# A change to a kernel

A Trainium2 kernel in raw Bass. Each change is traced through the code before it is run; then its result is given, and at the end why.

## The inputs

The reference program's inputs, by name, type and shape:

~~~text
L0_attn_x: float32 [2, 2048, 128]
L0_attn_W_in: float32 [642, 128]
L0_attn_conv_w: float32 [384, 1, 4]
L0_attn_conv_b: float32 [384]
L0_attn_A_log: float32 [2]
L0_attn_dt_bias: float32 [2]
L0_attn_D_skip: float32 [2]
L0_attn_W_out: float32 [128, 256]
L0_ffn_w_gate: float32 [128, 8]
L0_ffn_w_noise: float32 [128, 8]
L0_ffn_Wd: float32 [8, 128, 64]
L0_ffn_bd: float32 [8, 64]
L0_ffn_Wu: float32 [8, 64, 128]
L0_ffn_bu: float32 [8, 128]
L1_attn_W_q: float32 [128, 128]
L1_ffn_router_w: float32 [8, 128]
L1_ffn_w1: float32 [8, 512, 128]
L1_ffn_b1: float32 [8, 512]
L1_ffn_w2: float32 [8, 128, 512]
L1_ffn_b2: float32 [8, 128]
~~~

## The kernel

This version passes the check below. Parts that the changes do not touch are left out, as marked.

~~~python
from contextlib import ExitStack
import concourse.bass as bass
from concourse import mybir
F32 = mybir.dt.float32
F32R = mybir.dt.float32r
I32 = mybir.dt.int32
U32 = mybir.dt.uint32
ALU = mybir.AluOpType
ACT = mybir.ActivationFunctionType
AX = mybir.AxisListType
P = 128
TILE = 512
CH = TILE // P
NT = 8
NB = 2
NCHUNK = NT * CH
H = 2
N = 64
TAPS = 4
HIST = TAPS - 1
NE = 8
M0 = 4
FT = 4
EPS = 1e-5
SERIES = 9
T = NT // NB * TILE
TC = T // P
BLK = 512
NCAP = T // BLK
NBK = 2 * T // BLK + NE - 1
BIAS = FT + 1
ROW = P + 2
NROW = NE * NCAP + NBK - NE
C_ID, C_TRI, C_ONE, C_REV = 0, P, 2 * P, 3 * P
# ... lines 35 to 40 left out
class Steps:
    def __init__(self, sem, per):
        self.sem, self.per = sem, per
# ... lines 44 to 48 left out
    def wait(self, eng, back=0):
        eng.wait_ge(self.sem, self.base + self.k - back)
# ... lines 51 to 54 left out
    def end(self):
        assert self.k == self.per, (self.sem, self.k, self.per)
def weave(*parts):
    parts = list(parts)
    while parts:
        for p in list(parts):
            if next(p, parts) is parts:
                parts.remove(p)
def advance(part, n):
    for _ in range(n):
        next(part, None)
# ... lines 66 to 96 left out
POOL_ROUND = (
# ... lines 98 to 101 left out
    (),
    ((MOE, 11, 3), (SSD, 5, 1), (FRONT, 4, 0)),
    ((SSD, 6, 1), (FRONT, 5, 0)),
# ... lines 105 to 113 stand in the diff
        if i == 0:
            after_first()
def in_round(table, i, b, stages):
# ... lines 117 to 125 left out
def build_kernel(nc, x, xT, W_inT, conv_w, conv_b, A_log, dt_bias, D_skip, W_outT, w_gate, WdT, bd,
                 Wu, bu, Wq, router_wT, w1T, w2T, bias, const, sel, pad, out, wd, xs_d, ys_d):
    ctx = ExitStack()
    with ctx:
        def sb(name, shape, dt=F32):
            return ctx.enter_context(nc.sbuf_tensor(name, shape, dt))
        def bank(name):
            return ctx.enter_context(nc.psum_tensor(name, [P, 512], F32))
        def sem(name):
            return ctx.enter_context(nc.semaphore(name))
# ... lines 136 to 140 left out
        small_sb = sb("small_sb", [P, 3, H])
        Wout_sb = sb("Wout_sb", [P, H, P])
# ... lines 143 to 150 left out
        ident = const_sb[:, C_ID:C_ID + P]
# ... lines 152 to 176 left out
        BC = [sb(f"BC{b}", [P, TILE]) for b in range(NB)]
        xs = [sb(f"xs{b}", [P, H, TILE]) for b in range(NB)]
        z2 = [sb(f"z2{b}", [P, H, TILE]) for b in range(NB)]
# ... lines 180 to 182 left out
        E = sb("E", [P, H, CH, P])
        Cs = sb("Cs", [N, H, TILE])
        xdt = sb("xdt", [P, H, CH, P])
# ... lines 186 to 191 left out
        x1 = [sb(f"x1{b}", [P, CH, P]) for b in range(NB)]
        x1T = sb("x1T", [P, TILE])
        x1T_hi, x1T_lo = sb("x1T_hi", [P, TILE], F32R), sb("x1T_lo", [P, TILE], F32R)
        h0 = sb("h0", [P, M0, TILE])
# ... lines 196 to 201 left out
        stats = {k: (sb(f"bn{k}", [P, CH, 6]), sb(f"mv{k}", [P, CH, 2]), sb(f"rstd{k}", [P, CH]))
                 for k in ("ln1", "ln2", "ln4")}
        shift = {k: sb(f"shift{k}", [P, CH]) for k in ("ln1", "ln2", "ln4")}
# ... lines 205 to 223 left out
        pos = [sb(f"pos{b}", [P, 2, TC], U32) for b in range(NB)]
# ... lines 225 to 230 left out
        kb = [sb(f"kb{b}", [P, NBK]) for b in range(NB)]
        bmul = sb("bmul", [P, NBK, BIAS, NE])
        bsel = [sb(f"bsel{b}", [P, NBK, BIAS]) for b in range(NB)]
# ... lines 234 to 249 stand in the diff
        LATE = NT - 2
        s_first = sem("s_first")
        s_in0 = sem("s_in0")
# ... lines 253 to 276 left out
        s_state = Steps(sem("s_state"), 1 + CH * H)
        s_yd, s_yg = sem("s_yd"), sem("s_yg")
        s_ln = {k: (Steps(sem(f"s_{k}"), (2 * CH if k == "ln4" else 1) + CH + (CH - 1)),
                    sem(f"s_{k}v"), sem(f"s_{k}r")) for k in ("ln1", "ln2", "ln4")}
        s_norm = {k: sem(f"s_{k}n") for k in ("ln1", "ln2", "ln4")}
# ... lines 282 to 289 left out
        s_x2T, s_G = sem("s_x2T"), sem("s_G")
# ... lines 291 to 303 left out
        s_did0, s_did = sem("s_did0"), sem("s_did")
        s_xt, s_xehi, s_xelo = sem("s_xt"), sem("s_xehi"), sem("s_xelo")
        s_up, s_relu, s_hhi, s_hlo, s_down = (sem(n) for n in
# ... lines 307 to 314 stand in the diff
            pe.matmul(dst, a_hi, b_hi, start=start, stop=False)
            pe.matmul(dst, a_hi, b_lo, start=False, stop=False)
            return pe.matmul(dst, a_lo, b_hi, start=False, stop=stop)
        @block.sync
        def _(sp_):
# ... lines 320 to 337 left out
            def tile(t, b):
# ... lines 339 to 347 left out
                if t >= 1:
                    sp_.wait_ge(s_ln["ln1"][0].sem, s_ln["ln1"][0].per * (t - 1) + 1)
                sp_.dma_start(x_sb[:], x[:, CH * t:CH * (t + 1), :]).then_inc(s_x, 16)
            for t in range(NT):
                tile(t, t % NB)
                lo, hi = t % 4 * NROW // 4 * BLK, (t % 4 + 1) * NROW // 4 * BLK
# ... lines 354 to 371 stand in the diff
                              wd[bass.ds(e, 1), :, :].rearrange("o p q -> (o p) q")).then_inc(s_stage[n % 2], 16)
            def back(u):
                b, i = divmod(u, NT // NB)
# ... lines 375 to 401 stand in the diff
            bn, mv, _ = stats[k]
            if t >= 1:
                dve.wait_ge(s_ln[k][2], 4 * t)
# ... lines 405 to 409 left out
            for c in range(CH):
                st.wait(dve, back=CH - 1)
                ins = nc.vector.bn_aggr(mv[:, c, :], bn[:, c, :])
                if c == CH - 1:
                    ins.then_inc(s_ln[k][1], 1)
# ... lines 415 to 418 left out
        def ln_pool(pool, k, t):
            bn, mv, rstd = stats[k]
            L, r, per = nc.gpsimd, s_ln[k][2], 4
            pool.wait_ge(s_ln[k][1], t + 1)
            if t >= 1:
                pool.wait_ge(s_norm[k], t)
            L.tensor_scalar(rstd[:], mv[:, :, 1], EPS, None, ALU.add).then_inc(r, 1)
            L.tensor_scalar(shift[k][:], mv[:, :, 0], -1.0, None, ALU.mult).then_inc(r, 1)
            pool.wait_ge(r, per * t + 1)
            L.tensor_tensor(rstd[:], rstd[:], half[:], ALU.pow).then_inc(r, 1)
            pool.wait_ge(r, per * t + 3)
            L.tensor_tensor(shift[k][:], shift[k][:], rstd[:], ALU.mult).then_inc(r, 1)
        def ln_act(act, k, t, x):
            act.wait_ge(s_ln[k][2], 4 * (t + 1))
            for c in range(CH):
                ins = nc.scalar.activation(x[:, c, :], x[:, c, :], ACT.Identity,
                                           scale=stats[k][2][:, c:c + 1], bias=shift[k][:, c:c + 1])
            ins.then_inc(s_norm[k], 1)
# ... lines 437 to 484 left out
        def router_act(act, t):
            act.wait_ge(s_ra.sem, s_ra.per * t + 12)
# ... lines 487 to 587 left out
        def sorter_act(act, b):
            act.wait_ge(s_rb.sem, s_rb.per * b + R_EXP2)
            nc.scalar.activation(e2[:], dd[:], ACT.Exp).then_inc(s_rbexp, 1)
            act.wait_ge(s_rb.sem, s_rb.per * b + R_GZ)
            nc.scalar.activation(gz[:], gz[:], ACT.Exp).then_inc(s_rbexp, 1)
        @block.tensor
        def _(pe):
# ... lines 595 to 608 left out
            def ssd(t, b, k):
                if k < H:
# ... lines 611 to 616 left out
                    for c in range(CH):
                        mm = pe.transpose(ps4[3][:, c, :], xs[b][:, h, c * P:(c + 1) * P], ident)
                    mm.then_inc(s_ssd, 1)
# ... lines 620 to 623 left out
                    else:
                        if t >= 3:
                            pe.wait_ge(s_G, t - 2)
                        if t >= 1:
                            pe.wait_ge(s_state.sem, s_state.per * t)
                    pe.matmul(ps[(2, 5)[h]][:, :], ones, dAU[:, h, :, :], start=True, stop=True
                              ).then_inc(s_ssd, 1)
                elif k == 2:
                    pe.wait_ge(s_xdt, 2 * t + 2)
                    for c in range(CH):
                        mm = pe.transpose(ps4[3][:, c, 0:N], BC[b][0:N, c * P:(c + 1) * P],
                                          ident[0:N, 0:N])
                    mm.then_inc(s_ssd, 1)
                    pe.wait_ge(s_C0, 16 * (t + 1))
                    if t >= 1:
                        pe.wait_ge(s_ln["ln1"][0].sem, s_ln["ln1"][0].per * (t - 1) + LN_RES)
                    for c in range(CH):
                        q = slice(c * P, (c + 1) * P)
                        mm = pe.matmul(ps4[4][:, c, :], BC[b][0:N, q], C0[b][:, q], start=True, stop=True)
                    mm.then_inc(s_ssd, 1)
                elif k < 5:
# ... lines 645 to 648 left out
                    else:
                        pe.wait_ge(s_state.sem, s_state.per * t + 1 + CH)
                    for c in range(CH):
                        mm = pe.matmul(ps4[2][0:N, c, :], Bw[:, h, c, :], xdt[:, h, c, :],
                                       start=True, stop=True)
                    mm.then_inc(s_ssd, 1)
                elif k < 7:
# ... lines 656 to 658 left out
                    pe.wait_ge(s_state.sem, s_state.per * t + 1 + CH * (h + 1))
                    if h == 1:
                        pe.wait_ge(s_yd, 2 * t + 1)
                    else:
                        if t >= 1:
                            pe.wait_ge(s_yd, 2 * t)
                        if t >= 2:
                            pe.wait_ge(s_ln["ln2"][0].sem, s_ln["ln2"][0].per * (t - 2) + LN_RES)
# ... lines 667 to 669 left out
                    for c in range(CH):
                        mm = pe.matmul(ps4[5][:, c, :], state[:, h, c, :], Cs[:, h, c * P:(c + 1) * P],
                                       start=False, stop=c == CH - 1, skip_group_check=True)
                    mm.then_inc(s_ssd, 1)
                elif k == 7:
                    pe.wait_ge(s_yg, 2 * t + 2)
                    pe.wait_ge(s_M, 2 * t + 2)
                    if t >= 2:
                        pe.wait_ge(s_x2T, t - 1)
                    for c in range(CH):
                        for h in range(H):
                            mm = pe.matmul(ps4[4][:, c, :], yg[b][:, h, c * P:(c + 1) * P],
                                           Wout_sb[:, h, :], start=h == 0, stop=h == 1)
                    mm.then_inc(s_scan, 1)
            A, B, A4, B4 = ps[6], ps[7], ps4[6], ps4[7]
            def moe(t, b, k):
                if k == 1:
# ... lines 687 to 689 left out
                    for c in range(CH):
                        mm = pe.transpose(A4[:, c, :], x1[b][:, c, :], ident)
                    mm.then_inc(s_moe, 1)
                elif k == 2:
# ... lines 694 to 696 left out
                    for c in range(CH):
                        mm = pe.matmul(B[:, c * NE:(c + 1) * NE], x1T[:, c * P:(c + 1) * P], wgate_sb[:],
                                       start=True, stop=True)
                    mm.then_inc(s_moe, 1)
# ... lines 701 to 712 left out
                elif k == 6:
                    pe.wait_ge(s_ra.sem, s_ra.per * (t + 1))
                    pe.wait_ge(s_moeA, 6 * t + A_H2)
                    for c in range(CH):
                        mm = pe.transpose(A4[0:2 * NE, c, :], g16[:, c, :].bitcast(F32), ident)
                    mm.then_inc(s_moe, 1)
# ... lines 719 to 726 left out
                elif k in (9, 10):
# ... lines 728 to 730 left out
                    if t > LATE:
                        pe.wait_ge(s_x2T, t)
                    for c in (0, 1) if k == 9 else (2, 3):
# ... lines 734 to 737 left out
                        mm = pe.matmul(ps4[5][:, c, :], gT[:, q], bu_r[:, 1, :], start=False, stop=True)
                    if k == 10:
                        mm.then_inc(s_moeO, 1)
            def tail(t, b, k):
                if k == 1:
                    pe.wait_ge(s_norm["ln2"], t + 1)
                    pe.wait_ge(s_ln["ln1"][0].sem, s_ln["ln1"][0].per * min(t + 2, NT))
                    pe.wait_ge(s_M, 2 * min(t + 3, NT))
                    pe.wait_ge(s_state.sem, s_state.per * min(t + 3, NT))
                    if t < LATE:
                        for c in range(CH):
                            mm = pe.transpose(ps4[4][:, c, :], x2[:, c, :], ident)
                        mm.then_inc(s_tail, 1)
                    for c in range(CH):
                        mm = pe.matmul(ps[2 if t < LATE else 5][:, 0:P], x2[:, c, :], x2[:, c, :], start=c == 0,
                                       stop=c == CH - 1)
                    mm.then_inc(s_tail, 1)
                    if t >= LATE:
                        pe.wait_ge(s_G, t + 1)
                        for c in range(CH):
                            mm = pe.transpose(ps4[5][:, c, :], x2[:, c, :], ident)
                        mm.then_inc(s_tail, 1)
            def attention(b, bank, part):
                if part == 0:
                    pe.wait_ge(s_G, NT // NB * (b + 1))
                    pe.wait_ge(s_x2T, NT // NB * (b + 1))
# ... lines 764 to 774 left out
            def half(g, bank, lag):
                b, i = divmod(g, TC // 2)
# ... lines 777 to 780 left out
                for k in range(2):
                    c = 2 * i + k
                    u = NT // NB * b + c // CH
                    mm = pe.matmul(bank[:, k * (P + NE):(k + 1) * (P + NE)],
                                   x2T[:, u, (c % CH) * P:(c % CH + 1) * P], KR[b][:], start=True, stop=True)
                mm.then_inc(s_pre, 1)
            def ranks(b, bank):
                pe.wait_ge(s_rb.sem, s_rb.per * b + R_SUM)
# ... lines 789 to 795 left out
            def turn_x(n):
                pe.wait_ge(s_xg[n % 2], 16 * (n // 2 + 1))
                if n == 0:
                    pe.wait_ge(s_x2T, LATE)
                    pe.wait_ge(s_ln["ln1"][0].sem, s_ln["ln1"][0].per * NT)
# ... lines 801 to 821 stand in the diff
                if f == 0:
                    pe.wait_ge(s_xehi, n + 1)
                    pe.wait_ge(s_xelo, n + 1)
                    pe.wait_ge(s_stage[n % 2], 16 * (n // 2 + 1))
                if q == 0:
                    pe.wait_ge(s_rb.sem, s_rb.per)
                    pe.wait_ge(s_Bw, 2 * NT)
                if q >= RU:
                    pe.wait_ge(s_hhi, q + 1 - RU)
                r, st = slice(f * P, (f + 1) * P), stage[n % 2]
                mm3(pe, ps[up_bank[q % RU]][:, :], st[:, 0, r], st[:, 1, r], xe_hi[n % 2], xe_lo[n % 2]
                    ).then_inc(s_up, 1)
            def down(q):
                n, f = divmod(q, FT)
                pe.wait_ge(s_hhi, q + 1)
                if f == 0:
                    if n == 0:
                        pe.wait_ge(s_G, LATE)
                        pe.wait_ge(s_state.sem, s_state.per * NT)
# ... lines 841 to 844 left out
                r, st, i, dst = slice(f * P, (f + 1) * P), stage[n % 2], q % RH, ps[down_bank[n % 2]][:, :]
                pe.matmul(dst, st[:, 2, r], h1_hi[i], start=f == 0, stop=False)
# ... lines 847 to 864 stand in the diff
                    if q == QA + 1:
                        attention(1, ps[7], 1)
# ... lines 867 to 879 stand in the diff
                if i == NT and g < 4:
                    for k in (0, 1):
# ... lines 882 to 889 stand in the diff
                        f(*a)
                    ahead(i, g)
            def time_steps():
                pe.wait_ge(s_in0, 16 * 6)
                for n in range(NCHUNK):
                    mm = pe.matmul(ps[7][:, n * H:(n + 1) * H], xT_sb[:, n // CH, (n % CH) * P:(n % CH + 1) * P],
                                   Win_sb[:, 640:642], start=True, stop=True)
                mm.then_inc(s_p0["pe"], 1)
# ... lines 898 to 901 left out
                pe.matmul(ps[6][:, 0:H * NCHUNK], tri, flat, start=True, stop=True)
                pe.matmul(ps[5][:, 0:H * NCHUNK], ones, flat, start=True, stop=True).then_inc(s_p0["pe"], 1)
                pe.wait_ge(s_p0["act"], 4)
# ... lines 905 to 911 stand in the diff
            def split(t, b, k):
                if t == 1 and k == 0:
# ... lines 914 to 918 left out
                if t >= 1:
                    act.wait_ge(s_tap.sem, s_tap.per * t)
# ... lines 921 to 923 left out
            def front(t, b, k):
# ... lines 925 to 931 left out
                elif k < 5:
# ... lines 933 to 935 left out
                    S.activation(z2[b][:, k - 3, :], ps[(b + k) % 2][:, :], ACT.Tanh, scale=0.5
# ... lines 937 to 942 left out
                if 2 <= k < 5:
                    i = k - 2
                    act.wait_ge(s_tap.sem, s_tap.per * t + (TAPS - 1) * (i + 1))
# ... lines 946 to 957 left out
            def ssd(t, b, k):
                if k < H:
# ... lines 960 to 970 left out
                    S.activation(E[:, k, :, :], E[:, k, :, :], ACT.Exp, scale=-1.0).then_inc(s_exp, 1)
            A, B = ps[6], ps[7]
# ... lines 973 to 994 left out
            def tail(t, b, k):
                if k == 0:
                    ln_act(act, "ln2", t, x2)
                else:
                    act.wait_ge(s_tail, 2 * t + (1 if t < LATE else 2))
                    S.activation(x2T[:, t, :], ps[4 if t < LATE else 5][:, :], ACT.Copy).then_inc(s_x2T, 1)
# ... lines 1001 to 1007 left out
            def norm(g):
                b, i = divmod(g, TC // 2)
                act.wait_ge(s_ln3r, 4 * (g + 1))
                act.wait_ge(s_pev, g + 1)
                for k in range(2):
                    at = slice(2 * g + k, 2 * g + k + 1)
                    ins = S.activation(x3[b][:, 2 * i + k, 0:P], xp[:, g % 4, k, 0:P], ACT.Identity,
                                       scale=rstd3[:, at], bias=shift3[:, at])
                ins.then_inc(s_ln3n, 1)
            def split_x(n):
                act.wait_ge(s_xt, n + 1)
                if n == 0:
                    act.wait_ge(s_wst, 16 * NT)
                if n >= 2:
                    act.wait_ge(s_up, FT * (n - 1))
                S.activation(xe_hi[n % 2], ps[4][:, :], ACT.Copy).then_inc(s_xehi, 1)
            def out_y(n):
                b, j = divmod(n, NBK)
                act.wait_ge(s_down, FT * (n + 1))
                if n >= 2:
# ... lines 1028 to 1042 stand in the diff
                    if q >= RH:
                        act.wait_ge(s_hlo, q + 1 - RH)
                    S.activation(h1[q % RH], bank[:, :], ACT.Relu, bias=bsel[b][:, j, f:f + 1]
                                 ).then_inc(s_relu, 1)
                    if q >= RH:
# ... lines 1048 to 1069 stand in the diff
                        keep(2 * g + k, ps[k])
                if i == NT and 1 <= g < 5:
                    for k in (0, 1):
# ... lines 1073 to 1080 stand in the diff
                        f(*a)
                    ahead(i, g)
            def time_steps():
# ... lines 1084 to 1089 left out
                ps6v = ps[6][:, 0:H * NCHUNK].rearrange("p (n h) -> p n h", h=H)
                ps5v = ps[5][:, 0:H * NCHUNK].rearrange("p (n h) -> p n h", h=H)
# ... lines 1092 to 1094 left out
                S.activation(cols[:, :, :, K_REST], cols[:, :, :, K_REST], ACT.Exp).then_inc(s_p0["act"], 1)
                S.activation(cols[:, :, :, K_TOT], cols[:, :, :, K_TOT], ACT.Exp).then_inc(s_p0["act"], 1)
                act.wait_ge(s_in, 16 * 10)
# ... lines 1098 to 1104 stand in the diff
            p0 = Steps(s_p0chain, 0)
            p0.begin(0)
            def do(ins):
# ... lines 1108 to 1123 left out
            def taps(t, b, i):
# ... lines 1125 to 1129 left out
                for k in range(TAPS - 1):
                    if k:
                        s_tap.wait(dve)
                    s_tap.inc(V.scalar_tensor_tensor(out=a, in0=raw[:, i, k:k + TILE],
                                                     scalar=convw_sb[:, i, k:k + 1], in1=a,
                                                     op0=ALU.mult, op1=ALU.add))
# ... lines 1136 to 1138 left out
            def front(t, b, k):
                if 1 <= k < 4:
                    yield from taps(t, b, k - 1)
                if 3 <= k < 6:
# ... lines 1143 to 1145 left out
                    V.scalar_tensor_tensor(out=dst, in0=dst, scalar=1.0, in1=acc[:, i, :],
                                           op0=ALU.add, op1=ALU.mult).then_inc(s_conv, 1)
# ... lines 1148 to 1155 left out
            def ssd(t, b, k):
# ... lines 1157 to 1198 left out
                elif k < 7:
                    h = k - 5
                    dve.wait_ge(s_ssd, 10 * t + (S_Y0, S_Y1)[h])
                    V.scalar_tensor_tensor(out=yd[b][:, h, :], in0=xs[b][:, h, :],
                                           scalar=small_sb[:, 2, h:h + 1], in1=ps[5][:, :],
                                           op0=ALU.mult, op1=ALU.add).then_inc(s_yd, 1)
                    yield
                elif k == 8:
# ... lines 1207 to 1210 left out
                    if t >= 2:
                        dve.wait_ge(s_moe, 11 * (t - 2) + E_XT)
                        dve.wait_ge(s_ln["ln2"][0].sem, s_ln["ln2"][0].per * (t - 2) + LN_RES)
# ... lines 1214 to 1252 left out
            def tail(t, b, k):
                if k == 1:
                    dve.wait_ge(s_tail, 2 * t + (2 if t < LATE else 1))
                    V.tensor_tensor(G[t // (NT // NB)][:], G[t // (NT // NB)][:], ps[2 if t < LATE else 5][:, 0:P],
                                    ALU.add).then_inc(s_G, 1)
                    yield
            def attention(b, bank):
                dve.wait_ge(s_KIp, 2 * b + 1)
                V.tensor_tensor(KR[b][:, 0:P], bank[:, 0:P], ident, ALU.add)
                V.tensor_copy(Gr[:], bank[:, P:P + NE]).then_inc(s_Gr, 1)
                yield
            def attention2(b, bank):
                dve.wait_ge(s_KIp, 2 * b + 2)
                V.tensor_tensor(KR[b][:, P:P + NE], bank[:, P + NE:P + 2 * NE], rwc[:], ALU.add
                                ).then_inc(s_KI, 1)
                yield
            def stats3(g):
# ... lines 1270 to 1274 left out
                for k in range(2):
                    s_ln3.wait(dve, back=1)
# ... lines 1277 to 1291 left out
            def dest(n):
                b, j = divmod(n, NBK)
                dve.wait_ge(s_xg[n % 2], 16 * (n // 2 + 1))
# ... lines 1295 to 1306 stand in the diff
                dve.wait_ge(s_xt, n + 1)
                V.tensor_tensor(xe_lo[n % 2], ps[4][:, :], xe_hi[n % 2].bitcast(F32), ALU.subtract
                                ).then_inc(s_xelo, 1)
            def take_y(n):
                dve.wait_ge(s_yt, n + 1)
                if n >= RY:
# ... lines 1313 to 1319 stand in the diff
                for k in range(2):
                    at = slice(2 * g + k, 2 * g + k + 1)
                    ins = V.tensor_scalar(x3[b][:, 2 * i + k, 0:P], xp[:, g % 4, k, 0:P], rstd3[:, at], shift3[:, at],
                                          ALU.mult, ALU.add)
                ins.then_inc(s_ln3n, 1)
# ... lines 1325 to 1335 stand in the diff
                        if k == 1:
                            st.wait(dve, back=CH - 1)
                        st.inc(V.scalar_tensor_tensor(out=o[:, c, :], in0=y[:, k, c, :],
                                                      scalar=gate[b][:, k, at:at + 1],
                                                      in1=x3[b][:, at, 0:P] if k == 0 else o[:, c, :],
# ... lines 1341 to 1363 stand in the diff
                    if q == QA + 1:
                        weave(attention2(1, ps[7]))
                    if QA + 3 <= q < QA + 3 + TC // 2:
                        weave(stats3(TC // 2 + q - QA - 3))
                    if QA + 5 <= q < QA + 5 + TC // 2:
# ... lines 1369 to 1382 stand in the diff
                    yield from attention(0, ps[0])
                if (i, g) == (NT, 0):
# ... lines 1385 to 1388 left out
                if i == NT and 2 <= g < 6:
                    for k in (0, 1):
                        yield from logits3(2 * (g - 2) + k)
# ... lines 1392 to 1405 stand in the diff
                V.tensor_copy(sel_r[:], sel_sb)
                do(V.tensor_copy(bu_r[:, 0, :], bu_sb[:]))
# ... lines 1408 to 1412 left out
                raw_dt = ps[7][:, 0:H * NCHUNK].rearrange("p (n h) -> p n h", h=H)
                do(V.tensor_tensor(v_[:], raw_dt, small_sb[:, 1:2, :].to_broadcast([P, NCHUNK, H]), ALU.add))
# ... lines 1415 to 1417 left out
                do(V.tensor_scalar(s2[:], u_[:], 2.0, None, ALU.add))
# ... lines 1419 to 1422 left out
                for k in range(SERIES - 2, 0, -1):
                    do(V.scalar_tensor_tensor(out=q_[:], in0=q_[:], scalar=1.0 / (2 * k + 1), in1=s2[:],
                                              op0=ALU.add, op1=ALU.mult))
                do(V.tensor_scalar(q_[:], q_[:], 1.0, 2.0, ALU.add, ALU.mult))
                do(V.tensor_tensor(q_[:], q_[:], s_[:], ALU.mult))
                do(V.scalar_tensor_tensor(out=dtv[:], in0=v_[:], scalar=0.0, in1=q_[:], op0=ALU.max,
                                          op1=ALU.add))
                do(V.scalar_tensor_tensor(out=dA[:], in0=dtv[:], scalar=-1.0,
                                          in1=expA[:, :].unsqueeze(1).to_broadcast([P, NCHUNK, H]),
                                          op0=ALU.mult, op1=ALU.mult))
                dve.wait_ge(s_rwc, 1)
                V.scalar_tensor_tensor(out=rwc[:], in0=ps[4][:, 0:NE], scalar=-1.0 / P, in1=rw_sb[:],
                                       op0=ALU.mult, op1=ALU.add)
# ... lines 1436 to 1438 left out
                V.tensor_copy(cols[:, :, :, K_DA], dA[:]).then_inc(s_p0["dve"], 1)
                dve.wait_ge(s_prep, 1)
                dve.wait_ge(s_p0["act"], 4)
# ... lines 1442 to 1448 stand in the diff
        def _(pool):
            L = nc.gpsimd
            def split(t, b, k):
# ... lines 1452 to 1455 left out
                L.tensor_tensor(x_lo[b][:], xt, x_hi[b][:].bitcast(F32), ALU.subtract).then_inc(s_xlo, 1)
            def decays(t, b):
# ... lines 1458 to 1460 left out
                if t >= 2:
                    pool.wait_ge(s_exp, 2 * (t - 1))
                    pool.wait_ge(s_state.sem, s_state.per * (t - 1))
                L.tensor_copy(cur[b][:], cols[:, CH * t:CH * (t + 1), :, :]).then_inc(s_cur, 1)
                pool.wait_ge(s_cur, t + 1)
                for h in range(H):
                    if t >= 1:
                        pool.wait_ge(s_ssd, 10 * (t - 1) + (S_ROW0, S_ROW1)[h])
                    L.tensor_tensor(dAU[:, h, :, :], tri.unsqueeze(1).to_broadcast([P, CH, P]),
                                    cur[b][:, :, h, K_DA:K_DA + 1].to_broadcast([P, CH, P]), ALU.mult
                                    ).then_inc(s_dAU, 1)
            def parts(src, hi, lo, hisem, losem, n):
                L.tensor_copy(hi, src).then_inc(hisem, 1)
                pool.wait_ge(hisem, n)
                L.tensor_tensor(lo, src, hi.bitcast(F32), ALU.subtract).then_inc(losem, 1)
# ... lines 1476 to 1483 left out
            def ssd(t, b, k):
                if k < H:
                    h = k
                    pool.wait_ge(s_exp, 2 * t + h + 1)
                    L.affine_select(out=E[:, h, :, :], in_=E[:, h, :, :], compare_op=ALU.is_ge, fill=0.0,
# ... lines 1489 to 1491 left out
                    L.tensor_tensor(Cs[:, h, :], C0[b][:], Cs[:, h, :], ALU.mult).then_inc(s_Cs, 1)
                elif k in (5, 6):
# ... lines 1494 to 1496 left out
                    L.tensor_tensor(yg[b][:, h, :], yd[b][:, h, :], z2[b][:, h, :], ALU.mult
# ... lines 1498 to 1500 left out
            def moe(t, b, k):
                if k == 1:
# ... lines 1503 to 1505 left out
                    L.tensor_tensor(x1T_lo[:], x1T[:], x1T_hi[:].bitcast(F32), ALU.subtract
# ... lines 1507 to 1514 left out
            def norm3(g):
                at = slice(2 * g, 2 * g + 2)
                pool.wait_ge(s_ln3v, g + 1)
                L.tensor_scalar(rstd3[:, at], mv3[:, at, 1], EPS, None, ALU.add).then_inc(s_ln3r, 1)
                L.tensor_scalar(shift3[:, at], mv3[:, at, 0], -1.0, None, ALU.mult).then_inc(s_ln3r, 1)
                pool.wait_ge(s_ln3r, 4 * g + 1)
# ... lines 1521 to 1532 stand in the diff
                b = n // NBK
# ... lines 1534 to 1540 stand in the diff
                    for g in range(TC // 2):
                        if (QA + 4 + g) // FT == n:
# ... lines 1543 to 1552 stand in the diff
                for u in range(NT // NB, NT):
                    ln_pool(pool, "ln4", u)
            def ahead(i, g):
# ... lines 1556 to 1565 stand in the diff
                        f(*a)
                    ahead(i, g)
            rounds(round_, between)
            experts()
def layouts(i):
# ... lines 1571 to 1584 left out
    const[:, C_CAP:C_CAP + NE] = T * np.arange(NE) - 1
# ... lines 1586 to 1591 left out
    pad[:, P + 1] = T + np.arange(NROW * BLK)
    bias = np.concatenate([f["L1_ffn_b1"].reshape(NE, FT, P), f["L1_ffn_b2"].reshape(NE, 1, P)], 1)
# ... lines 1594 to 1620 left out
def kernel(**inputs):
# ... lines 1622 to 1627 left out
    for name, a in data.items():
        arrays[f"in_{name}"] = a
        args[name] = nc.dram_tensor(f"in_{name}", a.shape, mybir.dt.from_np(a.dtype), kind="ExternalInput").ap()
    args["out"] = nc.dram_tensor("out_x", (P, NCHUNK, P), F32, kind="ExternalOutput").ap()
    args["wd"] = nc.dram_tensor("w_split", (NE, P, 4 * TILE), F32).ap()
    args["xs_d"] = [nc.dram_tensor(f"x_sorted{b}", (NROW * BLK, ROW), F32).ap() for b in range(NB)]
    args["ys_d"] = [nc.dram_tensor(f"y_back{b}", (2 * T + NROW * BLK, P), F32).ap() for b in range(NB)]
# ... lines 1635 to 1638 left out
~~~

## The check

Each version is built for the chip and then run in the instruction-level simulator with its race detector on. The run must end, and the outputs must be finite and agree with the reference within bounds. A version can fail by a data race, a semaphore race, a deadlock, NaN or inf, wrong values, a read of memory that it has not written, or a refusal by the build. The simulator fills memory that was never written with NaN and refuses most reads of bytes that still belong to an earlier tile.

## Change 1, to the kernel above

~~~diff
--- before.py
+++ after.py
@@ -105,9 +105,8 @@
     ((FRONT, 6, 0),),
 )
 URGENT = ((MOE, 11), (SSD, 0), (SSD, 1), (SSD, 2), (SSD, 3), (SSD, 4), (SSD, 5), (SSD, 6), (TAIL, 1))
-QA = 10
+QA = 0
 QS = QA + 13
-HOOK = {(NT + 2, 1): 1, (NT + 2, 2): 1, (NT + 2, 3): 2, (NT + 2, 4): 2, (NT + 2, 5): 2, (NT + 2, 6): 2}
 def rounds(do, after_first):
     for i in range(NT + 3):
         do(i, i % 2)
@@ -234,16 +233,18 @@
         sched = [sb(f"sched{b}", [P, 2, NBK], I32) for b in range(NB)]
         xg = [sb(f"xg{b}", [P, CH, ROW]) for b in range(2)]
         stage = [sb(f"stage{b}", [P, 4, TILE], F32R) for b in range(2)]
-        RH, RU, RY, LAG = 4, 3, 4, 2
-        did, didf = [sb(f"did{b}", [P, CH], U32) for b in range(RY)], sb("didf", [P, CH])
+        RH, RU, RY, RD, LAG = 4, 3, 6, 8, 2
+        did, didf = [sb(f"did{b}", [P, CH], U32) for b in range(RD)], sb("didf", [P, CH])
         xe_hi, xe_lo = [wst[:, b, :] for b in range(2)], [wst[:, 2 + b, :] for b in range(2)]
         h1 = [acc[:, 0, :], acc[:, 1, :], raw[:, 0, 0:TILE], raw[:, 1, 0:TILE]]
         h1_hi = [x_hi[0][:], x_hi[1][:], Win_hi[:, 0:TILE], sb("h1_hi3", [P, TILE], F32R)[:]]
         h1_lo = [x_lo[0][:], x_lo[1][:], Win_lo[:, 0:TILE], sb("h1_lo3", [P, TILE], F32R)[:]]
         yT = [dAU[:, b, :, :].rearrange("p c q -> p (c q)") for b in range(2)]
-        ysb = [E[:, b, :, :] for b in range(2)] + [z2[0][:, h, :].rearrange("p (c q) -> p c q", c=CH) for h in range(H)]
-        yl = [v[:, :, :].rearrange("p k (c q) -> p k c q", c=CH) for v in xs]
-        o_sb = [xdt[:, b, :, :] for b in range(2)]
+        ysb = [E[:, b, :, :] for b in range(2)] + [v[:, h, :].rearrange("p (c q) -> p c q", c=CH)
+                                                 for v in z2 for h in range(H)]
+        yl = [v.rearrange("p k (c q) -> p k c q", c=CH) for v in
+              (xs[0][:, :, :], xs[1][:, :, :], h0[:, 0:2, :], h0[:, 2:4, :])]
+        o_sb = [xdt[:, b, :, :] for b in range(2)] + [v[:] for v in x1]
         ps = [bank(f"ps{i}") for i in range(8)]
         ps4 = [p[:, :].rearrange("p (c q) -> p c q", c=CH) for p in ps]
         up_bank, down_bank = (0, 1, 3), (2, 6)
@@ -307,8 +308,8 @@
                                               ("s_up", "s_relu", "s_hhi", "s_hlo", "s_down"))
         s_yT, s_yt, s_ysb = sem("s_yT"), sem("s_yt"), sem("s_ysb")
         s_ysc = [sem(f"s_ysc{b}") for b in range(RY)]
-        s_yl = [sem(f"s_yl{b}") for b in range(2)]
-        s_out = [sem(f"s_out{b}") for b in range(2)]
+        s_yl = [sem(f"s_yl{b}") for b in range(4)]
+        s_out = [sem(f"s_out{b}") for b in range(4)]
         block = ctx.enter_context(nc.Block())
         R_EXP2, R_GZ, R_SUM, R_POS, R_SCHED = 12, 13, 23, 29, 45
         def mm3(pe, dst, a_hi, a_lo, b_hi, b_lo, start=True, stop=True):
@@ -354,18 +355,20 @@
                 sp_.dma_start(xs_d[t // 4][lo:hi, :], pad[lo:hi, :]).then_inc(s_pad, 16)
             keep(NT - 1)
             sp_.wait_ge(s_wst, 16 * NT)
-            def load(n):
+            def load_x(n):
                 b, j = divmod(n, NBK)
                 if j == 0:
                     sp_.wait_ge(s_rb.sem, s_rb.per * b + R_SCHED)
                     sp_.wait_ge(s_scat, 16 * 2 * TC * (b + 1))
                 row = sp_.value_load(sched[b][0:1, 0, j:j + 1], min_val=0, max_val=NROW - 1)
-                e = sp_.value_load(sched[b][0:1, 1, j:j + 1], min_val=0, max_val=NE - 1)
                 if n >= 2:
                     sp_.wait_ge(s_xt, n - 1)
                     sp_.wait_ge(s_did, n - 1)
                 sp_.dma_start(xg[n % 2][:], xs_d[b].rearrange("(n p c) r -> n p c r", p=P, c=CH)[bass.ds(row, 1), :, :, :]
                               .rearrange("o p c r -> (o p) c r")).then_inc(s_xg[n % 2], 16)
+            def load_w(n):
+                b, j = divmod(n, NBK)
+                e = sp_.value_load(sched[b][0:1, 1, j:j + 1], min_val=0, max_val=NE - 1)
                 if n >= 2:
                     sp_.wait_ge(s_down, FT * (n - 1))
                 sp_.dma_start(stage[n % 2][:, :, :].rearrange("p k q -> p (k q)").bitcast(F32),
@@ -375,27 +378,36 @@
                 sp_.wait_ge(s_yg, 2 * NT)
                 for k in range(RY):
                     sp_.wait_ge(s_ysc[k], 16 * CH * (((b + 1) * NBK + RY - 1 - k) // RY))
-                if u >= 2:
-                    sp_.wait_ge(s_ln["ln4"][0].sem, s_ln["ln4"][0].per * (u - 2) + 2 * CH)
-                sp_.dma_start(yl[u % 2], ys_d[b][0:2 * T, :].rearrange("(s p c) q -> p s c q", s=2, p=P)
-                              [:, :, CH * i:CH * (i + 1), :]).then_inc(s_yl[u % 2], 16)
+                if u >= 4:
+                    sp_.wait_ge(s_ln["ln4"][0].sem, s_ln["ln4"][0].per * (u - 4) + 2 * CH)
+                sp_.dma_start(yl[u % 4], ys_d[b][0:2 * T, :].rearrange("(s p c) q -> p s c q", s=2, p=P)
+                              [:, :, CH * i:CH * (i + 1), :]).then_inc(s_yl[u % 4], 16)
             def store(u):
                 sp_.wait_ge(s_norm["ln4"], u + 1)
-                sp_.dma_start(out[:, CH * u:CH * (u + 1), :], o_sb[u % 2]).then_inc(s_out[u % 2], 16)
-            for n in range(NB * NBK):
-                load(n)
-                for u in range(NT // NB):
-                    if n == NBK + 4 + 2 * u:
-                        back(u)
-                    if n == NBK + 8 + 2 * u:
-                        store(u)
+                sp_.dma_start(out[:, CH * u:CH * (u + 1), :], o_sb[u % 4]).then_inc(s_out[u % 4], 16)
+            for b in range(NB):
+                last = NBK * (b + 1)
+                for n in range(NBK * b, last):
+                    if n % NBK == 0:
+                        load_x(n)
+                        load_x(n + 1)
+                        load_w(n)
+                    else:
+                        if n + 1 < last:
+                            load_x(n + 1)
+                        load_w(n)
+                    for u in range(NT // NB):
+                        if n == NBK + 6 + 2 * u:
+                            back(u)
+                        if n == NBK + 8 + 2 * u:
+                            store(u)
             for u in range(NT // NB, NT):
                 back(u)
-                if u > NT // NB:
-                    store(u - 1)
+            for u in range(NT // NB, NT - 1):
+                store(u)
             store(NT - 1)
-            for k in range(2):
-                sp_.wait_ge(s_out[k], 16 * NT // 2)
+            for k in range(4):
+                sp_.wait_ge(s_out[k], 16 * NT // 4)
         LN_RES = 1
         def ln_stats(dve, k, t, src):
             st = s_ln[k][0]
@@ -801,21 +813,17 @@
                 else:
                     pe.wait_ge(s_xehi, n)
                     pe.wait_ge(s_xelo, n)
-                if n == 4:
-                    pe.wait_ge(s_ysb, 1)
                 for c in range(CH):
                     mm = pe.transpose(ps4[4][:, c, :], xg[n % 2][:, c, 0:P], ident)
                 mm.then_inc(s_xt, 1)
             def turn_y(n):
                 pe.wait_ge(s_yT, n + 1)
                 if n == 0:
-                    pe.wait_ge(s_xehi, 4)
-                    pe.wait_ge(s_xelo, 4)
+                    pe.wait_ge(s_x2T, NT)
                 else:
-                    pe.wait_ge(s_x2T, NT)
                     pe.wait_ge(s_ysb, n)
                 for c in range(CH):
-                    mm = pe.transpose(ps4[4 if n == 0 else 5][:, c, :], yT[n % 2][:, c * P:(c + 1) * P], ident)
+                    mm = pe.transpose(ps4[5][:, c, :], yT[n % 2][:, c * P:(c + 1) * P], ident)
                 mm.then_inc(s_yt, 1)
             def up(q):
                 n, f = divmod(q, FT)
@@ -847,18 +855,17 @@
                 pe.matmul(dst, st[:, 3, r], h1_hi[i], start=False, stop=False)
                 pe.wait_ge(s_hlo, q + 1)
                 pe.matmul(dst, st[:, 2, r], h1_lo[i], start=False, stop=f == FT - 1).then_inc(s_down, 1)
-            def experts():
-                last = NB * NBK * FT
-                turn_x(0)
-                turn_x(1)
-                up(0)
-                up(1)
-                yield
-                for q in range(last):
+            def experts(b):
+                first, last = NBK * FT * b, NBK * FT * (b + 1)
+                turn_x(NBK * b)
+                turn_x(NBK * b + 1)
+                up(first)
+                up(first + 1)
+                for q in range(first, last):
                     n, f = divmod(q, FT)
                     if q + LAG < last:
                         up(q + LAG)
-                    if f == 1 and n + 2 < NB * NBK:
+                    if f == 1 and n + 2 < NBK * (b + 1):
                         turn_x(n + 2)
                     if q == QA:
                         attention(1, ps[7], 0)
@@ -867,13 +874,11 @@
                     if QA + 2 <= q < QA + 2 + TC // 2:
                         half(TC // 2 + q - QA - 2, ps[7], 1)
                     down(q)
-                    if f == 2 and n >= 1:
+                    if f == 2 and n > NBK * b:
                         turn_y(n - 1)
                     if q == QS + 3:
                         ranks(1, ps[7])
-                    yield
-                turn_y(NB * NBK - 1)
-                yield
+                turn_y(NBK * (b + 1) - 1)
             def ahead(i, g):
                 if (i, g) in ((NT - 1, 6), (NT - 1, 7)):
                     attention(0, ps[0], g - 6)
@@ -882,8 +887,6 @@
                         half(2 * g + k, ps[k], 2)
                 if (i, g) == (NT, 7):
                     ranks(0, ps[0])
-                advance(expert, HOOK.get((i, g), 0))
-            expert = experts()
             def round_(i, b):
                 for g, calls in enumerate(in_round(PE_ROUND, i, b, (None, front, ssd, moe, tail))):
                     for f, *a in calls:
@@ -905,7 +908,8 @@
                 pe.wait_ge(s_prep, 1)
             pe.wait_ge(s_prep0, 1)
             rounds(round_, time_steps)
-            weave(expert)
+            for b in range(NB):
+                experts(b)
         @block.scalar
         def _(act):
             S = nc.scalar
@@ -1028,15 +1032,15 @@
                     act.wait_ge(s_yt, n - 1)
                 S.activation(yT[n % 2], ps[down_bank[n % 2]][:, :], ACT.Identity, bias=bsel[b][:, j, FT:FT + 1]
                              ).then_inc(s_yT, 1)
-            def experts():
-                split_x(0)
-                split_x(1)
-                yield
-                for q in range(NB * NBK * FT):
+            def experts(b):
+                first, last = NBK * FT * b, NBK * FT * (b + 1)
+                split_x(NBK * b)
+                split_x(NBK * b + 1)
+                for q in range(first, last):
                     n, f = divmod(q, FT)
-                    b, j = divmod(n, NBK)
+                    j = n - NBK * b
                     bank = ps[up_bank[q % RU]]
-                    if j == 0 and f == 0:
+                    if q == first:
                         act.wait_ge(s_rb.sem, s_rb.per * (b + 1))
                         act.wait_ge(s_conv, 3 * NT)
                     act.wait_ge(s_up, q + 1)
@@ -1048,22 +1052,20 @@
                         act.wait_ge(s_down, q + 1 - RH)
                     S.activation(h1_hi[q % RH], bank[:, :], ACT.Relu, bias=bsel[b][:, j, f:f + 1]
                                  ).then_inc(s_hhi, 1)
-                    if f == 0 and n >= 1:
+                    if f == 0 and j >= 1:
                         out_y(n - 1)
-                    if f == 2 and n + 2 < NB * NBK:
+                    if f == 2 and j + 2 < NBK:
                         split_x(n + 2)
                     if QA + 2 <= q < QA + 2 + TC // 2:
                         keep(TC // 2 + q - QA - 2, ps[7])
                     if q == QS + 1:
                         sorter_act(act, 1)
-                    u, at = divmod(n - NBK - 6, 2)
+                    u, at = divmod(n - NBK - 8, 2)
                     if 0 <= u < NT // NB and at == 0 and f == 2:
-                        ln_act(act, "ln4", u, o_sb[u % 2])
-                    yield
-                out_y(NB * NBK - 1)
-                for u in range(NT // NB, NT):
-                    ln_act(act, "ln4", u, o_sb[u % 2])
-                yield
+                        ln_act(act, "ln4", u, o_sb[u % 4])
+                out_y(NBK * (b + 1) - 1)
+                if b == 1:
+                    ln_act(act, "ln4", NT // NB - 1, o_sb[NT // NB - 1])
             def ahead(i, g):
                 if i == NT and g < 4:
                     for k in (0, 1):
@@ -1073,8 +1075,6 @@
                         norm(2 * (g - 1) + k)
                 if (i, g) == (NT, 6):
                     sorter_act(act, 0)
-                advance(expert, HOOK.get((i, g), 0))
-            expert = experts()
             def round_(i, b):
                 for g, calls in enumerate(in_round(ACT_ROUND, i, b, (split, front, ssd, moe, tail))):
                     for f, *a in calls:
@@ -1098,7 +1098,8 @@
                 act.wait_ge(s_prep, 1)
             act.wait_ge(s_prep0, 1)
             rounds(round_, time_steps)
-            weave(expert)
+            for b in range(NB):
+                experts(b)
         @block.vector
         def _(dve):
             V = nc.vector
@@ -1295,12 +1296,12 @@
                 dve.wait_ge(s_rb.sem, s_rb.per * (b + 1))
                 if n >= 1:
                     dve.wait_ge(s_did, n)
-                if n >= RY:
-                    dve.wait_ge(s_ysc[n % RY], 16 * CH * (n // RY))
+                if n >= RD:
+                    dve.wait_ge(s_ysc[(n - RD) % RY], 16 * CH * ((n - RD) // RY + 1))
                 V.tensor_scalar(didf[:], xg[n % 2][:, :, P], kb[b][:, j:j + 1], float(T), ALU.not_equal, ALU.mult
                                 ).then_inc(s_did0, 1)
                 dve.wait_ge(s_did0, n + 1)
-                V.tensor_tensor(did[n % RY][:], didf[:], xg[n % 2][:, :, P + 1], ALU.add).then_inc(s_did, 1)
+                V.tensor_tensor(did[n % RD][:], didf[:], xg[n % 2][:, :, P + 1], ALU.add).then_inc(s_did, 1)
                 yield
             def low_x(n):
                 dve.wait_ge(s_xehi, n + 1)
@@ -1313,7 +1314,7 @@
                     dve.wait_ge(s_ysc[n % RY], 16 * CH * (n // RY))
                 if n == 0:
                     dve.wait_ge(s_scan, NT)
-                V.tensor_copy(ysb[n % RY], ps4[4 if n == 0 else 5]).then_inc(s_ysb, 1)
+                V.tensor_copy(ysb[n % RY], ps4[5]).then_inc(s_ysb, 1)
             def norm3(g):
                 b, i = divmod(g, TC // 2)
                 dve.wait_ge(s_ln3r, 4 * (g + 1))
@@ -1325,11 +1326,11 @@
                 yield
             def finish(u):
                 b, i = divmod(u, NT // NB)
-                st, y, o = s_ln["ln4"][0], yl[u % 2], o_sb[u % 2]
+                st, y, o = s_ln["ln4"][0], yl[u % 4], o_sb[u % 4]
                 st.begin(u)
-                dve.wait_ge(s_yl[u % 2], 16 * (u // 2 + 1))
-                if u >= 2:
-                    dve.wait_ge(s_out[u % 2], 16 * (u // 2))
+                dve.wait_ge(s_yl[u % 4], 16 * (u // 4 + 1))
+                if u >= 4:
+                    dve.wait_ge(s_out[u % 4], 16 * (u // 4))
                 for k in range(2):
                     for c in range(CH):
                         at = CH * i + c
@@ -1341,23 +1342,22 @@
                                                       op0=ALU.mult, op1=ALU.add))
                         yield
                 yield from ln_stats(dve, "ln4", u, o)
-            def experts():
+            def experts(b):
                 sort = sorter_dve(dve, 1, ps[7])
                 done = None
-                low_x(0)
-                low_x(1)
-                yield
-                for q in range(NB * NBK * FT):
+                for n in (NBK * b, NBK * b + 1):
+                    low_x(n)
+                    weave(dest(n))
+                for q in range(NBK * FT * b, NBK * FT * (b + 1)):
                     n, f = divmod(q, FT)
                     i = q % RH
                     dve.wait_ge(s_hhi, q + 1)
                     V.tensor_tensor(h1_lo[i], h1[i], h1_hi[i].bitcast(F32), ALU.subtract
                                     ).then_inc(s_hlo, 1)
-                    if f == 1:
-                        weave(dest(n))
-                    if f == 2 and n + 2 < NB * NBK:
+                    if f == 2 and n + 2 < NBK * (b + 1):
                         low_x(n + 2)
-                    if f == 3 and n >= 1:
+                        weave(dest(n + 2))
+                    if f == 3 and n > NBK * b:
                         take_y(n - 1)
                     if q == QA:
                         weave(attention(1, ps[7]))
@@ -1369,14 +1369,12 @@
                         weave(logits3(TC // 2 + q - QA - 5))
                         weave(norm3(TC // 2 + q - QA - 5))
                     advance(sort, {0: 7, 1: 6, 2: 4, 3: 6, 5: 6, 6: 7, 7: 7, 8: 6}.get(q - QS, 0))
-                    u, at = divmod(n - NBK - 5, 2)
+                    u, at = divmod(n - NBK - 7, 2)
                     if 0 <= u < NT // NB and at == 0:
                         if f == 0:
                             done = finish(u)
                         advance(done, (0, 6, 6, 5)[f])
-                    yield
-                take_y(NB * NBK - 1)
-                yield
+                take_y(NBK * (b + 1) - 1)
             sort0 = sorter_dve(dve, 0, ps[0])
             def ahead(i, g):
                 if (i, g) == (NT - 1, 7):
@@ -1392,14 +1390,12 @@
                 for _ in range({(NT, 6): 13, (NT, 7): 10, (NT + 1, 0): 12, (NT + 1, 1): 13, (NT + 1, 2): 2}.get((i, g), 0)):
                     next(sort0, None)
                     yield
-            expert = experts()
             def round_(i, b):
                 for g, calls in enumerate(in_round(DVE_ROUND, i, b, (None, front, ssd, moe, tail))):
                     urgent = [({front: FRONT, ssd: SSD, moe: MOE, tail: TAIL}[f], a[-1]) in URGENT
                               for f, *a in calls]
                     weave(*(f(*a) for (f, *a), u in zip(calls, urgent) if u))
                     weave(*(f(*a) for (f, *a), u in zip(calls, urgent) if not u), ahead(i, g))
-                    advance(expert, HOOK.get((i, g), 0))
             def time_steps():
                 dve.wait_ge(s_in, 16 * 10)
                 do(V.tensor_scalar(Wout_sb[:], Wout_sb[:], 0.5, None, ALU.mult))
@@ -1442,7 +1438,8 @@
                 V.tensor_tensor(cols[:, :, :, K_REST], cols[:, :, :, K_TOT], cols[:, :, :, K_CS], ALU.subtract
                                 ).then_inc(s_p0["dve"], 1)
             rounds(round_, time_steps)
-            weave(expert)
+            for b in range(NB):
+                experts(b)
             for u in range(NT // NB, NT):
                 weave(finish(u))
         @block.gpsimd
@@ -1521,12 +1518,13 @@
                 L.tensor_tensor(rstd3[:, at], rstd3[:, at], half[:, 0:2], ALU.pow).then_inc(s_ln3r, 1)
                 pool.wait_ge(s_ln3r, 4 * g + 3)
                 L.tensor_tensor(shift3[:, at], shift3[:, at], rstd3[:, at], ALU.mult).then_inc(s_ln3r, 1)
-            def scatter(b, c):
-                if c == 0:
+            def scatter(b, lo, hi):
+                if lo == 0:
                     pool.wait_ge(s_pad, 16 * 4 * (b + 1))
                     pool.wait_ge(s_ln3n, TC // 2 * (b + 1))
                     pool.wait_ge(s_rb.sem, s_rb.per * b + R_POS)
-                for k in range(2):
+                for i in range(lo, hi):
+                    c, k = divmod(i, 2)
                     L.indirect_dma_start(xs_d[b][:, :], bass.IndirectOffsetOnAxis(ap=pos[b][:, k, c:c + 1], axis=0),
                                          x3[b][:, c, :], None).then_inc(s_scat, 16)
             def put_y(n):
@@ -1534,7 +1532,7 @@
                 pool.wait_ge(s_ysb, n + 1)
                 pool.wait_ge(s_did, n + 1)
                 for c in range(CH):
-                    L.indirect_dma_start(ys_d[b][:, :], bass.IndirectOffsetOnAxis(ap=did[n % RY][:, c:c + 1], axis=0),
+                    L.indirect_dma_start(ys_d[b][:, :], bass.IndirectOffsetOnAxis(ap=did[n % RD][:, c:c + 1], axis=0),
                                          ysb[n % RY][:, c, :], None).then_inc(s_ysc[n % RY], 16)
             def experts():
                 for n in range(NB * NBK):
@@ -1543,10 +1541,9 @@
                             norm3(TC // 2 + g)
                     if n >= 1:
                         put_y(n - 1)
-                    if 8 <= n < 12:
-                        for c in range(4):
-                            scatter(1, 4 * (n - 8) + c)
-                    u, at = divmod(n - NBK - 5, 2)
+                    if 5 <= n < 13:
+                        scatter(1, 4 * (n - 5), 4 * (n - 4))
+                    u, at = divmod(n - NBK - 7, 2)
                     if 0 <= u < NT // NB and at == 0:
                         ln_pool(pool, "ln4", u)
                 put_y(NB * NBK - 1)
@@ -1556,10 +1553,9 @@
                 if i == NT and 1 <= g < 5:
                     for k in (0, 1):
                         norm3(2 * (g - 1) + k)
-                at = {(NT, 7): (0, 2), (NT + 1, 2): (2, 5), (NT + 1, 3): (5, 8), (NT + 1, 4): (8, 11),
-                      (NT + 1, 6): (11, 14), (NT + 1, 7): (14, 16)}.get((i, g), (0, 0))
-                for c in range(*at):
-                    scatter(0, c)
+                at = {(NT, 7): (0, 5), (NT + 1, 1): (5, 11), (NT + 1, 3): (11, 15), (NT + 1, 6): (15, 32)}.get((i, g))
+                if at:
+                    scatter(0, *at)
             def round_(i, b):
                 for g, calls in enumerate(in_round(POOL_ROUND, i, b, (split, front, ssd, moe, None))):
                     for f, *a in calls:
~~~

### Trace

1. Hunks in order.
- QA 10→0 (QS 13), and HOOK goes.
- RY 6, RD 8. `did` has 8 slots, `ysb` 6 (adds z2[1]), `yl` 4 (adds h0) and `o_sb` 4 (adds x1[0], x1[1]). `s_yl` and `s_out` become 4 each.
- SP: `load` splits into `load_x` and `load_w`; back/store times and slots change.
- PE: `turn_y(0)` moves from bank 4 to bank 5, the `s_ysb` wait in `turn_x(4)` goes, and experts run per batch.
- ACT: experts run per batch, and the ln4 schedule and tail change.
- DVE: dest comes earlier with a new wait; finish uses 4 slots and a new schedule.
- Pool: scatter is indexed by i, with a new schedule and `did[n % RD]`.

2. Constants: T=2048, TC=16, NBK=15, so batch 0 is n=0..14 (q=0..59) and batch 1 is n=15..29 (q=60..119).

3. Shapes. `h0` is [P,4,512], so `h0[:, 0:2, :]` rearranges to [P,2,4,128], as `xs` does. `z2` gives four [P,4,128] views. `x1` is [P,4,128]. All are F32, and only small semaphore and `did` growth is added.

4. Can SP starve PE? SP issues x0, x1, w0, x2, w1, x3, w2 and so on. `load_x(2)` waits s_xt≥1 and s_did≥1. `turn_x(0)` and the early `dest(0)` give these without stage[1]. `load_w(2)` waits s_down≥4, and PE reaches down(3) before it needs stage 2 at q=6. In the middle, `load_x(n+2)` follows `load_w(n)`, which waits s_down 4(n-1); that is complete before PE's (n,1). At the seam, `load_x(15)` waits for all 1024 of s_scat. Pool emits 32 scatters at n=5..12, inside batch 0's part of the loop. `load_x(16)` waits s_xt 15, met at n=12. No cycle appears.

5. QA=0. PE at q=0 runs `attention(1, ps[7], 0)`, which waits s_G 8 and s_x2T 8, so tail(7) is finished. DVE makes h1_lo(0) before its own attention, so down(0) is not blocked. Pool norm3(8..11) runs at n=1, (4..7)//4, needing stats3 from q=3..6. DVE norm3(8) at q=5 needs only pool's first of these. Pool put_y(0) needs take_y(0) at q=7, and DVE norm3(12) is at q=9. The order holds.

6. Bank 5 for `turn_y(0)`: it waits s_x2T NT, and PE has already waited s_G NT at q=0, so both readers of ps[5] in the tail are done. `turn_x` no longer shares bank 4 with y, so the removed `s_ysb` wait had only that purpose.

7. `did` reuse. dest(8) waits s_ysc[0]≥64, which is put_y(0). dest(15) waits s_ysc[1]≥128, which is put_y(7). Could put_y(n-2) fill that count? It needs take_y(n-2), which itself waits for put_y(n-8). The counts are not mixed.

8. `ysb[4:6]` on z2[1]: take_y(0) waits s_scan 8. Those matmuls follow s_yg 16, the pool reads of z2. That closes it. back(0) for b=0 waits (20-k)//6 = 3,3,3,2,2,2, which sums to 15 puts. For b=1, (35-k)//6 is 5 for each k, which sums to 30.

9. h0 and x1 reuse comes at n=25 and n=26, behind puts of batch 0 whose chain starts after every engine's rounds. Some last readers are in lines left out.

10. ln4 on DVE and Pool: divmod(n-22,2) gives u=0..3 at n=22,24,26,28, and back(u) is at n=21,23,25,27. Both engines also cover u=4..7 at the end.

11. ln4 on ACT: `divmod(n - NBK - 8, 2)` gives u=0,1,2,3 at n=23,25,27,29, with n=29 giving 6 → (3,0). So ln_act(3) already runs at q=118. After the loop, `if b == 1: ln_act(act, "ln4", NT // NB - 1, o_sb[NT // NB - 1])` runs it for u=3 again. Its wait, s_ln r≥16, is already met. It therefore writes o_sb[3] = x1[1] in place a second time.

12. Is that second write ordered with the store? SP at n=29 runs `store(3)`: it waits `s_norm["ln4"]`≥4, given by ACT at q=118, and then the DMA reads o_sb[3], incrementing s_out[3]. ACT next does q=119, then out_y(29) (s_down 120, s_yt 28), then the second ln_act. None of those waits comes from s_out[3] or from SP after the store; load_w(29) precedes it. The DMA read and the ACT write are unordered. They are also close in time: the store issues at the end of ACT's q=118 work, and the DMA page puts about 2 µs fixed on each transfer. The output of tile 3 may also be normalised twice.

13. A second unordered pair: the repeated ln_act reads rstd and shift, while ln_pool(4) needs of ACT only s_norm≥4 before rewriting them. The first run already supplied that 4.

14. What of u=4..7 on ACT? The old loop `for u in range(NT // NB, NT)` is removed, and after `experts(b)` ACT's block ends at `@block.vector`. s_norm["ln4"] ends at 5 (four in the loop and one repeat). ln_pool(4) and ln_pool(5) pass; ln_pool(6) waits s_norm≥6 for ever. SP store(4) passes on 5 with tile 4 not normalised, and store(5) waits for 6 for ever. This hang is certain if the run gets that far.

15. Order of meeting. The second ln_act runs right after down(119). The hang is met only after put_y(29), back(4..7), finish and store(4). The unordered write against the store's read is on every schedule, since no semaphore leads from that DMA to ACT, and the race detector sees it at the ACT write. Forecast: the version fails with a data race on o_sb[3]; the deadlock at s_norm["ln4"] is the close alternative should the detector not stop the run.

Verdict before the run: it fails with a data race (chance of passing: 2 in 100).

### Result

The version deadlocked.

~~~text
DeadlockException: Deadlock detected!
simulate(): machine quiescent with 5 timeline(s) still parked — deadlock:
  Core 0: ACT waits for PE, PE waits for SP, SP waits for ACT.
  Core 0: ACT is stuck at I-5782 (EventSemaphore, just before kernel.py:1027): s_xt (Sem187) is 25 and must be >= 26. PE I-4009 (Matmult, kernel.py:817) would add 1, but comes 4 instructions after I-4005, where PE is stuck; 4 more instructions would add to it.
  Core 0: PE is stuck at I-4005 (EventSemaphore, just before kernel.py:817): s_xg1 (Sem182) is 192 and must be >= 208. SP I-949 (DMACopy, kernel.py:367) would add 16, but comes 10 instructions after I-925, where SP is stuck; 2 more instructions would add to it.
  Core 0: SP is stuck at I-925 (DMACopy, kernel.py:387): s_ln4n (Sem152) is 0 and must be >= 1. ACT I-5788 (Activation, kernel.py:446) would add 1, but comes 5 instructions after I-5782, where ACT is stuck; 4 more instructions would add to it.
  Core 0: PL is stuck at I-9541 (EventSemaphore, just before kernel.py:1535): s_ysb (Sem197) is 22 and must be >= 23. DVE I-8237 (TensorCopy, kernel.py:1317) would add 1, but comes 8 instructions after I-8224, where DVE is stuck; 7 more instructions would add to it.
  Core 0: DVE is stuck at I-8224 (EventSemaphore, just before kernel.py:1309): s_xehi (Sem188) is 25 and must be >= 26. ACT I-5783 (Activation, kernel.py:1027) would add 1, but comes 1 instruction after I-5782, where ACT is stuck; 4 more instructions would add to it.
~~~

## Trying a fix

ACT, PE and SP wait in a ring. SP is at n=23 in `store(0)`, on s_ln4n≥1, which `ln_act` gives at ACT's (23, f=2). ACT stops earlier in that step, in `split_x(25)`, on s_xt≥26; PE's `turn_x(25)` waits s_xg1≥208, thirteen loads, and `load_x(25)` belongs to SP's n=24. The change moved `ln_act` from NBK+6 to NBK+8 but left `store` at NBK+8. DVE and PL merely follow. Storing at NBK+9+2u puts `load_x(25)` ahead, where swapping ACT's calls would leave SP's loads behind the store. u=3 then falls at n=30, so the tail must store it. Step 14's missing `ln_act(4..7)`, and steps 11 to 13's repeat, remain: the last call becomes that loop.

~~~diff
--- before.py
+++ after.py
@@ -400,9 +400,9 @@
                         if n == NBK + 6 + 2 * u:
                             back(u)
-                        if n == NBK + 8 + 2 * u:
+                        if n == NBK + 9 + 2 * u:
                             store(u)
             for u in range(NT // NB, NT):
                 back(u)
-            for u in range(NT // NB, NT - 1):
+            for u in range(NT // NB - 1, NT - 1):
                 store(u)
             store(NT - 1)
@@ -1066,5 +1066,6 @@
                 out_y(NBK * (b + 1) - 1)
                 if b == 1:
-                    ln_act(act, "ln4", NT // NB - 1, o_sb[NT // NB - 1])
+                    for u in range(NT // NB, NT):
+                        ln_act(act, "ln4", u, o_sb[u % 4])
             def ahead(i, g):
                 if i == NT and g < 4:
~~~

Stores 0 to 2 come at n=24, 26, 28, each behind the load that ACT's preceding `split_x` needs; store 3 follows back(4..7), which wait only for puts and finish(0..3). ACT normalises each tile once, so s_norm reaches 8 and each s_out 32. The remaining risk is the first use of h0 and x1 as yl and o_sb slots, which the deadlock hid and whose last readers stand partly in left-out lines; the put chain likely orders them. Chance of passing: 86 in 100.

The patched version passed the check.

The run passed, not on a chip; no run tested a hunk alone. The ring is cured. Stores 0 to 2 move one block later, and store 3 waits behind `back(4..7)`. Running `ln_act` ahead of `split_x(n + 2)` on ACT is another place to break the ring, which no run tested. The forecast's "wait only for puts and finish(0..3)" is false: `back` also waits for `s_yg`. Its "put chain likely orders them" guessed at left-out lines.

## Why change 1 failed

The rule comes from the code's waits: on an in-order queue, a store that waits must not stand before a load that its own producer needs first. The kernel before the change ran `ln_act` two blocks earlier, at n=21, behind `split_x(23)`, and `load(23)` stood before the store. A chip would hang too: the Trainium skill's "Debugging Trainium Hangs" names an unsatisfiable set of semaphore waits as a cause.

The trace in hindsight. Step 4 went wrong. It tested "`load_x(n+2)` follows `load_w(n)`" and closed with "No cycle appears", leaving out the store that stands between them at n=23. Step 1's "back/store times and slots change" passed over the fact that the loop's `store` kept `NBK + 8 + 2 * u`. Step 10 listed the `back` times, and step 12 examined only `store(3)` at n=29, where no further `load_x` follows. Walking n=23 and n=24 would have shown w23, store(0), back(1), x25 on SP, against split_x(25), ln_act(0) on ACT.

Steps 11 to 14 found real flaws in the printed code, but the failing run stopped before them, so no run showed them: the repeated `ln_act` for u=3, unordered with the store's read, and the missing ACT work for u=4..7, which parks `ln_pool(6)` and `store(5)`. The patched version has neither, since the loop over `range(NT // NB, NT)` takes the place of the repeat. Step 15 ranked the race first because the earlier ring was missed. Its "on every schedule" is false, since the ring stops every schedule before `store(3)`.

To carry over. When a change moves a store, its producer or the loads on an in-order queue that carries both, write out that queue around each store that waits. Check that the store's producer does not first need, directly or through another engine, a load queued behind that store.
